# A change to a kernel

A Trainium2 kernel in raw Bass. Each change is traced through the code before it is run; then its result is given, and at the end why.

## The inputs

From the reference program:

~~~python
kernel_name = 'mk_vit_tower_d2_tok_img256_r4_0e9126'
~~~

The reference program's inputs, by name, type and shape:

~~~text
x: float32 [64, 64, 64, 3]
L0_tok_fc0_w: float32 [3, 32]
L0_tok_fc0_b: float32 [32]
L0_tok_ln0_g: float32 [32]
L0_tok_ln0_b: float32 [32]
L0_tok_w1r: float32 [4, 32, 32, 12, 12]
L0_tok_w1i: float32 [4, 32, 32, 12, 12]
L0_tok_w2r: float32 [4, 32, 32, 12, 12]
L0_tok_w2i: float32 [4, 32, 32, 12, 12]
L0_tok_conv_w: float32 [4, 32, 32]
L0_tok_conv_b: float32 [4, 32]
L0_tok_ln_g: float32 [4, 32]
L0_tok_ln_b: float32 [4, 32]
L0_tok_fc1_w: float32 [32, 128]
L0_tok_fc1_b: float32 [128]
L0_tok_fc2_w: float32 [128, 64]
L0_tok_fc2_b: float32 [64]
L0_tok_fc3_w: float32 [64, 1]
L0_tok_fc3_b: float32 [1]
L0_attn_Wqkv: float32 [64, 1536]
L0_attn_bqkv: float32 [1536]
L0_attn_W0: float32 [512, 64]
L0_attn_b0: float32 [64]
L0_ffn_W1: float32 [64, 256]
L0_ffn_b1: float32 [256]
L0_ffn_Wg: float32 [256, 8]
L0_ffn_bg: float32 [8]
L0_ffn_Wd: float32 [8, 256, 64]
L0_ffn_bd: float32 [8, 64]
L1_attn_E: float32 [64, 256]
L1_attn_Dx: float32 [256, 64]
L1_attn_Dy: float32 [256, 64]
L1_ffn_Wg: float32 [64, 8]
L1_ffn_bg: float32 [8]
L1_ffn_bias: float32 [8]
L1_ffn_W1: float32 [8, 64, 128]
L1_ffn_b1: float32 [8, 128]
L1_ffn_W2: float32 [8, 128, 64]
L1_ffn_b2: float32 [8, 64]
~~~

## The kernel

This version passes the check below. Parts that the changes do not touch are left out, as marked.

~~~python
from contextlib import ExitStack
import concourse.bass as bass
from concourse import mybir
import numpy as np
F32 = mybir.dt.float32
I32 = mybir.dt.int32
ALU = mybir.AluOpType
ACT = mybir.ActivationFunctionType
AX = mybir.AxisListType
IMGS, S, CH, CIN = 64, 64, 32, 3
LAYERS, M1, M2 = 4, 12, 12
GROUP, UNITS = 16, 2
GROUPS = IMGS // GROUP
UIMG = GROUP // UNITS
NA, NB = 4, 2
KX = 2 * M1
KQ = M2 // 4
STAGES = LAYERS + 1
NCH = S // 4
UCOLS = S * NA * CH
EPS = 1e-5
AX_EMBED, AX_ROWS, AX_A, AX_B, AX_MIX, AX_C = 1, 4, 4, 2, 3, 4
# ... lines 23 to 31 stand in the diff
CHUNKS_GROUP = STAGES * UNITS * NCH
START = 1
MLP_BLOCKS = NB * S // 8
FC1_GROUP = UNITS * MLP_BLOCKS * 2
FC2_GROUP = FC1_GROUP // 2
FC1, FC2 = 128, 64
TOK_DMAS = 4 * NB
def dft_tables():
    n = np.arange(S)
    ky = np.arange(M2)
    kx = np.concatenate([np.arange(M1), np.arange(S - M1, S)])
    w_ang = 2 * np.pi * np.outer(n, ky) / S
    r_ang = 2 * np.pi * np.outer(n, kx) / S
    fwd_w = np.zeros((NB, S, 2 * NB, 2, M2))
# ... lines 46 to 55 left out
    inv_r = np.zeros((KX, 2, 2, 2, 2, S // 2))
    for d in range(2):
        for j in range(2):
            inv_r[:, 0, d, j, d] = np.cos(r_ang[turn[j]].T)
            inv_r[:, 1, d, j, d] = np.sin(r_ang[turn[j]].T)
# ... lines 61 to 68 left out
    flat = np.zeros((LAYERS, LAYERS, NB, 4, NA))
    for l in range(LAYERS):
# ... lines 71 to 81 left out
    return {
        "t_fwd_w": fwd_w.reshape(128, 96).astype(f), "t_fwd_re": fwd_re.reshape(128, 96).astype(f),
        "t_fwd_im": fwd_im.reshape(128, 96).astype(f), "t_inv_r": inv_r.reshape(96, 128).astype(f),
        "t_inv_w": inv_w.reshape(128, 128).astype(f), "t_ident": ident.astype(f), "t_center": center.astype(f),
        "t_flat": flat.reshape(LAYERS, -1).astype(f), "t_spread": spread.astype(f), "t_mask": mask.reshape(97, 32).astype(f),
    }
def tokenizer(nc, t, tok, named):
    ctx = ExitStack()
    def sb(name, shape):
        return ctx.enter_context(nc.sbuf_tensor(name, shape, F32))
    def sem(name):
        return named.enter_context(nc.semaphore(name))
    with ctx:
        mix_scratch = nc.dram_tensor("mix_scratch", (LAYERS, 128, 4 * M1 * KQ * 2 * CH), F32, kind="Internal").ap()
# ... lines 96 to 103 left out
        MODE = 4 * UIMG
        XC = KX * KQ * 2 * MODE
        xs = sb("xs", [128, XC + MODE])
        HN = NB * M2 * NA
        ys = t_w[:, 768:768 + M1 * HN]
        yn = t_w[:, 768 + M1 * HN:768 + 2 * M1 * HN]
        YC = 2 * 8 * KX * UIMG
        yd = sb("yd", [128, UNITS * YC])
        sq = sb("sq", [128, 2, 512])
        xn = sb("xn", [128, 2, 512])
        ssum = sb("ssum", [128, 4, 16])
        var = sb("var", [128, 4, 16])
        rstd = sb("rstd", [128, 4, 16])
# ... lines 117 to 123 stand in the diff
        inv_r = sb("inv_r", [96, 128])
        inv_w = sb("inv_w", [128, 128])
        biasw = sb("biasw", [128, 2 * CH])
        dc = sb("dc", [128, LAYERS, MODE])
        ident = sb("ident", [128, 128])
        convw = sb("convw", [128, LAYERS, 128])
        gb = sb("gb", [128, 2, STAGES])
        f1w = sb("f1w", [128, FC1])
        f2w = sb("f2w", [128, FC2])
        f3w = sb("f3w", [128, 32])
        fb = sb("fb", [128, 3])
        def xb_of(u):
            return yd[:, u * YC:u * YC + NA * S * CIN]
# ... lines 137 to 144 left out
        aux = [ctx.enter_context(nc.psum_tensor(f"aux{i}", [128, 512], F32)) for i in range(2)]
        wide = [*main, *aux]
        p_sum, p_cent, p_neg = (sem(n) for n in ("p_sum", "p_cent", "p_neg"))
        p_store = [sem(f"p_store{i}") for i in range(4)]
        p_raw = [sem(f"p_raw{i}") for i in range(2)]
        p_zero, p_small, p_pe, p_done, p_bias, p_bstore = (
            sem(n) for n in ("p_zero", "p_small", "p_pe", "p_done", "p_bias", "p_bstore"))
# ... lines 152 to 156 left out
        cload = xs[0:CH, 0:LAYERS * 128]
        cmat = xs[0:CH, 1024:1056]
        braw = ys[0:LAYERS, 0:CH]
        bsum = ys[0:LAYERS, 256:257]
# ... lines 161 to 165 left out
        with nc.Block() as block:
            @block.sync
            def _(sp):
                sp.wait_ge(p_zero, 4)
                loads = [(fwd_w[:, :], t["t_fwd_w"]), (fwd_re[:, :], t["t_fwd_re"]), (fwd_im[:, :], t["t_fwd_im"]),
                         (inv_w[:, :], t["t_inv_w"]), (inv_r[:, :], t["t_inv_r"]), (ident[:, :], t["t_ident"]),
# ... lines 172 to 174 left out
                         (braw, t["L0_tok_conv_b"]), (dc[0:LAYERS, :, :].rearrange("p l n -> p (l n)"), t["t_flat"]),
# ... lines 176 to 178 left out
                for a in range(NA):
                    rows = slice(32 * a, 32 * a + 32)
                    loads.append((cload.rearrange("o (l a c) -> o l a c", l=LAYERS, a=NA)[:, :, a, :],
# ... lines 182 to 184 left out
                    for l in range(LAYERS):
# ... lines 186 to 195 left out
                for n in range(LAYERS):
# ... lines 197 to 206 left out
            def _(dve):
# ... lines 208 to 211 left out
                for j in range(2):
                    dve.memset(aux[j][:, :], 0.0)
# ... lines 214 to 217 left out
                for n in range(LAYERS):
# ... lines 219 to 237 left out
                dve.scalar_tensor_tensor(out=biasw[0:LAYERS, 0:CH], in0=bsum.to_broadcast([LAYERS, CH]), scalar=-1.0 / CH, in1=braw,
# ... lines 239 to 244 left out
                dve.tensor_tensor(embw_of(0).rearrange("p (m o) -> p m o", o=CH),
                                  mask.unsqueeze(2).to_broadcast([97, 32, CH]),
                                  aux[0][0:97, 0:CH].unsqueeze(1).to_broadcast([97, 32, CH]), ALU.mult).then_inc(p_done, 1)
                dve.wait_ge(p_pe, 2)
                for l in range(LAYERS):
                    for a in range(NA):
                        dve.tensor_copy(convw[32 * a:32 * a + 32, l, 32 * a:32 * a + 32],
                                        aux[1][32 * a:32 * a + 32, 32 * l:32 * l + 32])
            @block.scalar
            def _(act):
                def load(n):
                    for q, names in enumerate((("w1r", "w1i"), ("w1i", "w1r"), ("w2r", "w2i"), ("w2i", "w2r"))):
# ... lines 257 to 260 left out
                for n in range(LAYERS):
                    if n + 1 < LAYERS:
# ... lines 263 to 266 left out
                        act.wait_ge(p_cent, 8 * n + 2 * k + 1)
                        for q in (32, 96):
                            v = mixw[q:q + 32, NK * k:NK * k + NK].rearrange("p (n s o) -> p n s o", s=2, o=CH)[:, :, 0, :]
                            act.mul(v, v, -1.0).then_inc(p_neg, 1)
            @block.tensor
            def _(pe):
                pe.wait_ge(p_small, 16 * N_SMALL)
                pe.wait_ge(p_done, 2)
                pe.matmul(aux[0][0:97, 0:CH], spread, ecen, start=True, stop=True).then_inc(p_pe, 1)
                for l in range(LAYERS):
                    mm = pe.matmul(aux[1][:, 32 * l:32 * l + 32], cload[:, 128 * l:128 * l + 128], cmat,
                                   start=True, stop=True)
                mm.then_inc(p_pe, 1)
# ... lines 280 to 285 stand in the diff
        row_free = [sem(f"row_free{i}") for i in range(2)]
        turn_full, turn_free = (sem(n) for n in ("turn_full", "turn_free"))
        mixw_in, xs_zero, y_ready, y_stored = (sem(n) for n in ("mixw_in", "xs_zero", "y_ready", "y_stored"))
        x_in = [sem(f"x_in{u}") for u in range(UNITS)]
        yd_in = [sem(f"yd_in{u}") for u in range(UNITS)]
        fc1_full, g1_done, fc2_full, g2_done, tok_out = (
            sem(n) for n in ("fc1_full", "g1_done", "fc2_full", "g2_done", "tok_out"))
        hv = h[:, :].rearrange("p (u n w) -> p u n w", u=UNITS, w=S)
        pv = pix[:, :].rearrange("p (c a r) -> p c a r", r=S, a=NA)
        zv = zq[:, :].rearrange("p (r a d e i) -> p r a d e i", r=S // 2, a=NA, d=2, e=2)
        tv = t_w[:, :].rearrange("p (j b s k c) -> p j b s k c", j=2, b=NB, s=2, k=M2)
        mv = mixw[:, :].rearrange("p (f s x y n) -> p f s x y n", f=2, s=2, x=M1, y=KQ)
        xv = xs[:, 0:XC].rearrange("p (x n b k a) -> p x n b k a", x=KX, n=2 * KQ, b=NB, k=4)
        yv = ys.rearrange("p (x b k a) -> p x b k a", x=M1, b=NB, a=NA)
        ydv = yd[0:96, :].rearrange("p (u o s n a) -> p u o s n a", u=UNITS, o=CH // 2, s=2, a=NA)
        def tok_of(u):
            return (pix[:, 4096:8192] if u == 0 else zq[:, :]).rearrange("p (k r b w) -> p k r b w", k=8, r=4, b=NB)
        def base_of(g, s, u, l=None):
            if l is not None:
                return (g * CHUNKS_GROUP + l * (UNITS * NCH) + (START + (UNITS + u) * NCH),
                        g * AX_GROUP + l * AX_LAYER + (START + AX_STAGE0 + u * (AX_LAYER // 2)))
            chunks = g * CHUNKS_GROUP + (START + (s * UNITS + u) * NCH)
# ... lines 308 to 314 stand in the diff
            return n + max(0, c - depth + 1)
        def pe_aux(pe, j, n):
            pe.wait_ge(aux_free[j], n)
        def pe_embed(pe, g, u):
            _, n = base_of(g, 0, u)
            pe.wait_ge(x_in[u], (g + 1) * ((UIMG + 1) * 16))
            for j in range(2):
                pe_aux(pe, j, n)
                for i in range(4):
                    o = (4 * j + i) * 96
                    mm = pe.transpose(aux[j][0:96, 128 * i:128 * i + 128], xb_of(u)[:, o:o + 96], ident[:, :])
# ... lines 326 to 352 stand in the diff
                                       embw_of(u)[:, 512 * (c % 2):512 * (c % 2) + 512], start=True, stop=True)
                    else:
                        if c % 2 == 0:
                            for half in range(2):
                                rows = slice(64 * half, 64 * half + 48)
                                pe.wait_ge(main_free, after(m, c + half, 6))
                                pe.matmul(wide[(c + half) % 6][:, :], inv_w[rows, :], zq[rows, 256 * c:256 * c + 512],
                                          start=True, stop=False)
                        for i in range(4):
                            mm = pe.matmul(bank[:, 128 * i:128 * i + 128], h[:, (u * S + 4 * c + i) * 128:(u * S + 4 * c + i) * 128 + 128],
                                           convw[:, layer, :] if l is None else convw[:, bass.ds(layer, 1), :], start=False, stop=(i == 3))
                    mm.then_inc(main_full, 1)
                if LAG <= c < NCH + LAG:
                    d = c - LAG
                    pe.wait_ge(main_free, m + d + 1)
                    pe.wait_ge(tp_free, after(m, d, 1 if turns else 2))
                    for i in range(4):
                        mm = pe.transpose(tp[0 if turns else d % 2][:, 128 * i:128 * i + 128], xn[:, d % 2, 128 * i:128 * i + 128],
                                          ident[:, :])
                    mm.then_inc(tp_full, 1)
                if turns and c > LAG:
                    d = c - LAG - 1
                    pe.wait_ge(tp_free, m + d + 1)
                    pe.wait_ge(turn_free, after(turn_of(g, u, l), d, 1))
                    for i in range(4):
# ... lines 378 to 385 stand in the diff
                rows = (g * UNITS + u) * AX_ROWS + START
                for k in range(4 * AX_ROWS):
                    j, first = k % 2, k % 4 < 2
                    if first:
                        pe_aux(pe, j, n + k // 4)
                    else:
                        pe.wait_ge(row_free[j], rows + k // 4)
                    for i in range(4):
                        mm = pe.transpose((aux if first else tp)[j][:, 128 * i:128 * i + 128],
                                          h[:, (u * S + 4 * k + i) * 128:(u * S + 4 * k + i) * 128 + 128], ident[:, :])
                    mm.then_inc(aux_full[j] if first else row_full[j], 1)
                n = n + AX_ROWS
                for j in range(2):
# ... lines 399 to 405 stand in the diff
                pe_aux(pe, j, n + k // 2)
                for i in range(8):
                    mm = pe.matmul(aux[j][:, 48 * i:48 * i + 96],
                                   pv[:, c0 + i, 2 * ap:2 * ap + 2, :].rearrange("p a r -> p (a r)"),
                                   fwd_w[:, :], start=True, stop=True, skip_group_check=True)
                mm.then_inc(aux_full[j], 1)
            n = n + AX_A
            for j in range(2):
                pe.wait_ge(aux_free[j], n)
            if u == 0:
                pe.wait_ge(mixw_in, (g * LAYERS + (0 if s == 0 else (l + 1)) + 1) * 16)
            for k in range(2 * AX_B):
                j, ap, b = k % 2, k // 2, k % 2
                pe_aux(pe, j, n + k // 2)
                for y in range(KQ):
                    for part, table in enumerate((fwd_re, fwd_im)):
                        mm = pe.matmul(aux[j][:, 96 * y:96 * y + 96], tv[:, ap, b, part, 4 * y:4 * y + 4].rearrange("p k c -> p (k c)"),
                                       table[:, :], start=(part == 0), stop=(part == 1), skip_group_check=True)
                mm.then_inc(aux_full[j], 1)
            n = n + AX_B
            for j in range(2):
                pe.wait_ge(aux_free[j], n)
            for k in range(2 * AX_MIX):
                j, y, x0 = k % 2, k // 2, M1 // 2 * (k % 2)
                pe_aux(pe, j, n + k // 2)
                for x in range(M1 // 2):
                    for part in range(2):
                        for half in range(2):
                            at = (((half * M1 + x0 + x) * KQ + y) * 2 + part) * MODE
                            flat = k == 0 and x == 0 and half == 0
                            mm = pe.matmul(aux[j][64 * half:64 * half + 64, MODE * x:MODE * x + 2 * MODE],
                                           mv[:, half, part, x0 + x, y, :], xs[:, at:at + 2 * MODE],
                                           start=(part == 0), stop=(part == 1 and not flat), skip_group_check=True)
                    if k == 0 and x == 0:
                        mm = pe.matmul(aux[j][0:64, 0:MODE], biasw[:, :],
                                       dc[:, 0, :] if s == 0 else dc[:, bass.ds(l + 1, 1), :].rearrange("p l n -> p (l n)"), start=False, stop=True, skip_group_check=True)
                mm.then_inc(aux_full[j], 1)
# ... lines 443 to 449 left out
        def mlp_base(g, u):
            return (g * AX_GROUP + (START + AX_GROUP - (UNITS - u) * AX_MLP),
                    g * FC1_GROUP + (START + u * (FC1_GROUP // 2)),
                    g * FC2_GROUP + (START + u * (FC2_GROUP // 2)))
        def pe_mlp(pe, g, u):
            n, f1, f2 = mlp_base(g, u)
            if u == 0:
                pe.wait_ge(main_free, g * CHUNKS_GROUP + (START + CHUNKS_GROUP))
                pe.wait_ge(tp_free, g * CHUNKS_GROUP + (START + CHUNKS_GROUP))
            hb = h[:, :].rearrange("p (u k n) -> p u k n", u=UNITS, n=512)
            for k in range(MLP_BLOCKS + 2):
# ... lines 461 to 478 left out
                if k >= 3 and k % 2:
                    d = k - 2
                    j = d // 2 % 2
                    pe_aux(pe, j, n + d // 4)
                    pe.wait_ge(g2_done, f2 + d + 1)
                    for i in range(4):
                        mm = pe.matmul(aux[j][32 * i:32 * i + 32, :], f3w[:, :], g2_of(d - 1 + i // 2)[:, i % 2, :],
                                       start=True, stop=True)
                    mm.then_inc(aux_full[j], 1)
        def copy(eng, j, out, in_):
            return eng.tensor_copy(out, in_) if j == 0 else eng.copy(out, in_)
        def drain_embed(eng, j, g, u):
            _, n = base_of(g, 0, u)
            if u == 0:
# ... lines 493 to 505 stand in the diff
            if s == 0:
                n = n + AX_EMBED
                for k in range(j, 4 * AX_ROWS, 2):
                    first = k % 4 < 2
                    if first:
                        eng.wait_ge(aux_full[j], n + (k // 4 + 1))
                    else:
                        eng.wait_ge(row_full[j], (g * UNITS + u) * AX_ROWS + (START + k // 4 + 1))
                    copy(eng, j, pv[:, :, :, 4 * k:4 * k + 4].rearrange("p c a r -> p a c r"),
# ... lines 515 to 522 stand in the diff
                eng.wait_ge(aux_full[j], n + (k // 2 + 1))
                out = tv[:, ap, :, :, :, c0:c0 + 8].rearrange("p b s k c -> p (b s k) c")
                copy(eng, j, out, aux[j][:, 0:384].rearrange("p (c n) -> p n c", c=8)).then_inc(aux_free[j], 1)
            n = n + AX_A
            for k in range(j, 2 * AX_B, 2):
                ap, b = k // 2, k % 2
                eng.wait_ge(aux_full[j], n + (k // 2 + 1))
                for ky in range(4):
                    rows = slice(32 * ky, 32 * ky + 32)
                    out = xv[rows, :, :, b, ky, 2 * ap:2 * ap + 2].rearrange("p x n a -> p n a x")
                    ins = copy(eng, j, out, aux[j][rows, 0:288].rearrange("p (n a x) -> p n a x", n=2 * KQ, a=2))
                ins.then_inc(aux_free[j], 1)
            n = n + AX_B
            for k in range(j, 2 * AX_MIX, 2):
                y, x0 = k // 2, M1 // 2 * (k % 2)
                eng.wait_ge(aux_full[j], n + (k // 2 + 1))
                copy(eng, j, yv[:, x0:x0 + M1 // 2, :, 4 * y:4 * y + 4, :].rearrange("p x b k a -> p (x b) (k a)"),
                     aux[j][:, 0:192].rearrange("p (m z) -> p m z", z=4 * NA)).then_inc(aux_free[j], 1)
            if j == 0:
                eng.wait_ge(aux_free[0], n + AX_MIX)
                eng.wait_ge(aux_free[1], n + AX_MIX)
                eng.tensor_scalar(yn, ys, -1.0, None, ALU.mult).then_inc(y_ready, 1)
        def dve_newton(dve, m, c):
            v, y, w = (x[:, 2:4, :].rearrange("p k n -> p (k n)") for x in (var, rstd, newton_w))
            done = (m - START) * NEWTON_OPS + (START + (c // 4) * 4 * NEWTON_OPS)
            dve.wait_ge(red_done, m + c + 1)
            dve.tensor_scalar(v, ssum[:, 2:4, :].rearrange("p k n -> p (k n)"), EPS / CUBIC ** 2, None, ALU.add).then_inc(newton, 4)
            dve.wait_ge(main_free, after(m, c, 4))
            dve.wait_ge(newton, done + 4)
            dve.tensor_scalar(y.bitcast(I32), v.bitcast(I32), -0.5, float(0x5f3759df), ALU.mult, ALU.add).then_inc(newton, 4)
            dve.wait_ge(newton, done + 8)
            dve.tensor_tensor(w, y, y, ALU.mult).then_inc(newton, 4)
            dve.wait_ge(newton, done + 12)
            dve.tensor_tensor(w, w, v, ALU.mult).then_inc(newton, 4)
            dve.wait_ge(newton, done + 16)
            dve.scalar_tensor_tensor(out=w, in0=w, scalar=-10 / 3, in1=w, op0=ALU.add, op1=ALU.mult).then_inc(newton, 4)
            dve.wait_ge(newton, done + 20)
            dve.scalar_tensor_tensor(out=y, in0=w, scalar=5.0, in1=y, op0=ALU.add, op1=ALU.mult).then_inc(newton, 4)
            dve.wait_ge(newton, done + 24)
            dve.scalar_tensor_tensor(out=w, in0=y, scalar=-0.5 * CUBIC ** 2, in1=y, op0=ALU.mult, op1=ALU.mult).then_inc(newton, 4)
            dve.wait_ge(newton, done + 28)
            dve.tensor_tensor(w, w, v, ALU.mult).then_inc(newton, 4)
            dve.wait_ge(newton, done + 32)
            dve.scalar_tensor_tensor(out=y, in0=w, scalar=1.5, in1=y, op0=ALU.add, op1=ALU.mult).then_inc(newton, 4)
        def wait_rstd(dve, m, c):
            if c % 4 < 2:
# ... lines 569 to 575 stand in the diff
                dve.wait_ge(tp_full, after(m, d, 2))
                dve.tensor_tensor(xn[:, d % 2, :].rearrange("p (n c) -> p n c", c=CH),
                                  wide[d % 6][:, :].rearrange("p (n c) -> p n c", c=CH),
                                  rstd[:, d % 4, :].unsqueeze(2).to_broadcast([128, 16, CH]),
                                  ALU.mult).then_inc(main_free, 1)
            for c in range(NCH):
                dve.wait_ge(sq_full, m + c + 1)
                if c >= 4:
                    wait_rstd(dve, m, c - 4)
                dve.tensor_reduce(ssum[:, c % 4, :], sq[:, c % 2, :].rearrange("p (n c) -> p n c", c=CH), AX.X,
                                  ALU.add).then_inc(red_done, 1)
                if c >= 3:
                    scale(c - 3)
                if c % 4 == 3:
# ... lines 590 to 596 stand in the diff
            turns = l is not None
            for c in range(NCH + LAG + (1 if turns else 0)):
                if c < NCH:
                    act.wait_ge(main_full, m + c + 1)
                    act.wait_ge(red_done, after(m, c, 2))
                    act.activation(sq[:, c % 2, :], wide[c % 6][:, :], ACT.Square,
                                   scale=CH ** -0.5 / (CUBIC if c % 4 >= 2 else 1)).then_inc(sq_full, 1)
                if LAG <= c < NCH + LAG:
                    d = c - LAG
                    act.wait_ge(p_small, 16 * N_SMALL)
                    act.wait_ge(tp_full, m + d + 1)
                    bank = tp[0 if turns else d % 2]
                    if s == 0:
                        out = hv[:, u, :, 4 * d:4 * d + 4].rearrange("p n w -> p w n")
                        in_ = bank[:, :].rearrange("p (w n) -> p w n", w=4)
                    else:
                        out, in_ = h[:, (u * NCH + d) * 512:(u * NCH + d) * 512 + 512], bank[:, :]
                    act.activation(out, in_, fn,
                                   bias=gb[:, 1, stage:stage + 1] if l is None else gb[:, 1, bass.ds(stage, 1)],
                                   scale=gb[:, 0, stage:stage + 1] if l is None else gb[:, 0, bass.ds(stage, 1)]).then_inc(tp_free, 1)
                if turns and c > LAG:
                    d = c - LAG - 1
# ... lines 619 to 624 stand in the diff
                if c % 4 < 2:
                    pool.wait_ge(red_done, m + c + 1)
                    pool.tensor_tensor(var[:, c % 4, :], ssum[:, c % 4, :], eps[:, :], ALU.add).then_inc(var_done, 2)
                    pool.wait_ge(var_done, m + 4 * (c // 4) + 2 * (c % 4 + 1))
                    pool.wait_ge(main_free, after(m, c, 4))
                    pool.tensor_tensor(rstd[:, c % 4, :], var[:, c % 4, :], mhalf[:, :], ALU.pow).then_inc(rstd_done, 2)
        def act_mlp(act, g, u):
            n, f1, f2 = mlp_base(g, u)
            for k in range(MLP_BLOCKS + 1):
                if k < MLP_BLOCKS:
                    for q in range(2):
                        act.wait_ge(fc1_full, f1 + 2 * k + q + 1)
                        act.activation(g1_of(k)[:, 2 * q:2 * q + 2, :].rearrange("p j n -> p (j n)"), main2[q][:, :], ACT.Gelu,
                                       bias=fb[:, 0:1]).then_inc(g1_done, 1)
# ... lines 639 to 643 left out
        def dve_mlp(dve, g, u):
            n = g * AX_GROUP + (START + AX_GROUP - (UNITS - u) * AX_MLP)
            for k in range(2 * AX_MLP):
                j = k % 2
                dve.wait_ge(aux_full[j], n + (k // 2 + 1))
                dve.tensor_scalar(tok_of(u)[:, k].rearrange("p r b w -> p (r b w)"), aux[j][:, :], fb[:, 2:3], None,
                                  ALU.add).then_inc(aux_free[j], 1)
# ... lines 651 to 657 left out
        def sp_spectrum(sp, g, s, u, l):
            fwd = (g * (LAYERS * UNITS) + (0 if s == 0 else l * UNITS + UNITS) + u)
            sp.wait_ge(y_ready, fwd + 1)
            for half in range(2):
                for ro, ri, src in ((0, 0, ys), (0, 1, yn), (1, 0, ys), (1, 1, ys)):
                    part = ri if ro == 0 else 1 - ri
                    rows = 64 * half + 32 * part
                    dst = y_scratch[u].rearrange("(f x r o s m) -> f r s o x m", f=2, x=M1, r=2, o=CH, s=2)[half, ri, ro]
                    sp.dma_start(dst, src[rows:rows + 32, :].rearrange("o (x m) -> o x m", x=M1)).then_inc(y_stored, 16)
            sp.wait_ge(y_stored, fwd * 128 + 144)
            sp.dma_start(yd[0:96, u * YC:(u + 1) * YC], y_scratch[u].rearrange("(p n) -> p n", p=96)).then_inc(yd_in[u], 16)
        def sp_mixw(sp, layer):
            sp.dma_start(mixw[:, :], mix_scratch[bass.ds(layer, 1)].rearrange("a p n -> (a p) n")).then_inc(mixw_in, 16)
        def sp_tok(sp, g, u):
            n = g * AX_GROUP + (START + AX_GROUP - (UNITS - u) * AX_MLP)
            for j in range(2):
                sp.wait_ge(aux_free[j], n + AX_MLP)
            for q in range(4):
                for b in range(NB):
                    k2, ap = q // 2, q % 2
                    img = g * GROUP + (u * UIMG + b * NA + 2 * ap)
                    sp.dma_start(tok[bass.ds(img, 2)].rearrange("i (k q r) w -> q i k r w", q=2, r=4)[k2],
                                 tok_of(u)[32 * q:32 * q + 2, :, :, b, :]).then_inc(tok_out, 16)
        def program(eng, embed, layer, last, mlp):
            with eng.Fori(0, GROUPS) as g:
                embed(g)
                with eng.Fori(0, LAYERS - 1) as l:
                    layer(g, l)
                last(g)
                mlp(g)
        with nc.Block() as block:
            @block.tensor
# ... lines 690 to 707 stand in the diff
                program(pe, embed, layer, last, mlp)
            def drains(eng, j, main_of, mlp_of):
# ... lines 710 to 726 stand in the diff
                program(eng, embed, layer, last, mlp)
# ... lines 728 to 734 stand in the diff
                drains(dve, 0, dve_main, dve_mlp)
            @block.scalar
            def _(act):
                for k in range(4):
                    act.wait_ge(p_store[k], 64 * LAYERS)
                act.dma_start(mixw[:, :], mix_scratch[0]).then_inc(mixw_in, 16)
                act.wait_ge(xs_zero, 1)
                drains(act, 1, act_main, act_mlp)
            @block.gpsimd
            def _(pool):
                def one(s):
                    def f(g, l=None):
                        for u in range(UNITS):
                            pool_main(pool, g, s, u, l)
                    return f
                program(pool, one(0), one(1), one(LAYERS), lambda g: None)
            @block.sync
            def _(sp):
                sp.dma_start(start_scratch[0:1, :], eps[0:1, :]).then_inc(y_stored, 16)
                sp.dma_start(start_scratch[1:2, :], eps[0:1, :]).then_inc(tok_out, 16)
                with sp.Fori(0, GROUPS) as g:
                    sp.wait_ge(main_full, g * CHUNKS_GROUP + START)
# ... lines 757 to 760 left out
                    with sp.Fori(0, LAYERS - 1) as l:
# ... lines 762 to 769 left out
                sp.wait_ge(mixw_in, (GROUPS * LAYERS + 1) * 16)
N_SMALL = 16 + NA * (1 + 2 + 2 * LAYERS + 1) + 4
# ... lines 772 to 792 left out
def blocks(nc, t, tok, out, named):
    ctx = ExitStack()
    def sb(name, shape):
        return ctx.enter_context(nc.sbuf_tensor(name, shape, F32))
    def sems(tag, *names):
        return [named.enter_context(nc.semaphore(f"{tag}_{n}")) for n in names]
    with ctx:
# ... lines 800 to 892 left out
        def normalise(call, src, dst, residual=None, transpose=None):
# ... lines 894 to 898 left out
            with nc.Block() as block:
                @block.vector
                def _(dve):
                    for k in range(parts + 2):
# ... lines 903 to 913 left out
                        if k >= 2:
# ... lines 915 to 919 left out
                            if residual is not None:
                                dve.wait_ge(s_out, p0 + k - 1)
                                dve.tensor_tensor(residual[:, i, :], residual[:, i, :], dst[:, i, :], ALU.add).then_inc(s_add, 1)
                    if transpose is not None:
# ... lines 924 to 927 left out
                def _(act):
# ... lines 929 to 932 left out
                    if transpose is not None:
                        for k in range(1, NT // 4, 2):
                            act.wait_ge(s_t, t0 + k + 1)
                            act.copy(zt[0:64, 512 * k:512 * k + 512], ps[k][0:64, :]).then_inc(s_ev, 1)
# ... lines 937 to 944 left out
                if transpose is not None:
# ... lines 946 to 953 left out
        def project(pe, bank, section, hp, r0):
            first = section * TOK + r0
            for seg in range(3):
# ... lines 957 to 960 left out
                mm = pe.matmul(bank[:, at:at + 3 * (m1 - m0 - 1) + 1:3], wqkv[:, w:w + 128], zt[:, m0:m1],
                               start=True, stop=True, skip_group_check=True)
# ... lines 963 to 966 left out
        with nc.Block() as block:
            @block.tensor
            def _(pe):
                for n, (sec, hp, r) in enumerate(jobs):
# ... lines 971 to 980 left out
            def _(act):
                for n in range(1, len(jobs), 2):
                    sec, hp, r = jobs[n]
                    act.wait_ge(a_full, n + 1)
                    act.copy(qk[:, sec, hp, r:r + 512], ps[n % 8][:, :]).then_inc(a_e1, 1)
# ... lines 986 to 1053 left out
        with nc.Block() as block:
# ... lines 1055 to 1073 left out
            def _(act):
                for c in range(NCK):
                    for hp in range(HP):
# ... lines 1077 to 1079 left out
                        act.copy(vt[:, c % 2, hp, :], ps[hp][:, :]).then_inc(v_sb, 1)
# ... lines 1081 to 1118 left out
        def combine(dve, s_y, banks, bias, weights, s_b, s_w, s_r, s_a):
            def half(n, at, width=512):
# ... lines 1121 to 1123 left out
            for n in range(NT + 3):
                if n < NT:
# ... lines 1126 to 1128 left out
                    dve.tensor_tensor(half(n, 12288), banks[n % 4][:, :], bias, ALU.add).then_inc(s_b, 1)
                if 1 <= n <= NT:
# ... lines 1131 to 1134 left out
                    dve.tensor_tensor(half(d, 12800).rearrange("p (e d) -> p e d", d=D),
                                      half(d, 12288).rearrange("p (e d) -> p e d", d=D),
                                      weights[:, NE * d:NE * d + NE].unsqueeze(2).to_broadcast([128, NE, D]),
                                      ALU.mult).then_inc(s_w, 1)
                if 2 <= n <= NT + 1:
# ... lines 1140 to 1143 left out
                    dve.tensor_reduce(summed(d), half(d, 12800).rearrange("p (e d) -> p d e", d=D), AX.X, ALU.add).then_inc(s_r, 1)
# ... lines 1145 to 1216 left out
        with nc.Block() as block:
# ... lines 1218 to 1234 left out
            def _(act):
# ... lines 1236 to 1238 left out
                for c in range(8):
                    act.wait_ge(r_rf, c + 1)
                    act.copy(rb[:, 512 * c:512 * c + 512], ps[4 + c % 4][:, :]).then_inc(r_rs, 1)
# ... lines 1242 to 1303 left out
        with nc.Block() as block:
# ... lines 1305 to 1329 left out
            def _(act):
                for n in range(NT // 4):
                    act.wait_ge(y_v, n + 1)
                    act.copy(z[:, 4 * n:4 * n + 4, :],
# ... lines 1334 to 1340 left out
        with nc.Block() as block:
            @block.tensor
            def _(pe):
# ... lines 1344 to 1351 left out
                for c in range(NCK + 1):
# ... lines 1353 to 1359 left out
                    if c >= 1:
                        for i in range(4):
# ... lines 1362 to 1365 left out
                            for e in range(NE):
                                w = PADN if e < NE - 1 else D
                                mm = pe.matmul(ps[4 + n % 4][:, D * e:D * e + w], eh[:, (c - 1) % 2, e, 128 * i:128 * i + 128],
                                               x2[:, :, :].rearrange("p e d -> p (e d)")[:, D * e:D * e + w],
                                               start=True, stop=True, skip_group_check=True)
# ... lines 1371 to 1448 left out
~~~

## The check

Each version is built for the chip and then run in the instruction-level simulator with its race detector on. The run must end, and the outputs must be finite and agree with the reference within bounds. A version can fail by a data race, a semaphore race, a deadlock, NaN or inf, wrong values, a read of memory that it has not written, or a refusal by the build. The simulator fills memory that was never written with NaN and refuses most reads of bytes that still belong to an earlier tile.

## Change 1, to the kernel above

~~~diff
--- before.py
+++ after.py
@@ -23,9 +23,8 @@
 AX_FWD = AX_A + AX_B + AX_MIX
 AX_MLP = 4
 AX_STAGE0 = UNITS * (AX_EMBED + AX_ROWS + AX_FWD)
-AX_LAYER = UNITS * (AX_C + AX_FWD)
-AX_LAST = UNITS * AX_C
-AX_GROUP = AX_STAGE0 + (LAYERS - 1) * AX_LAYER + AX_LAST + UNITS * AX_MLP
+AX_LAYER = UNITS * AX_FWD
+AX_GROUP = AX_STAGE0 + (LAYERS - 1) * AX_LAYER + UNITS * AX_MLP
 NEWTON_OPS = 9
 LAG = 5
 CUBIC = 3 / 8
@@ -117,7 +116,7 @@
         mhalf = sb("mhalf", [128, 16])
         eps = sb("eps", [128, 16])
         newton_w = sb("newton_w", [128, 4, 16])
-        start = sb("start", [1, 24])
+        start = sb("start", [1, 28])
         fwd_w = sb("fwd_w", [128, 96])
         fwd_re = sb("fwd_re", [128, 96])
         fwd_im = sb("fwd_im", [128, 96])
@@ -280,6 +279,8 @@
         main_full, main_free, sq_full, red_done, var_done, rstd_done, newton, tp_full, tp_free = (
             sem(n) for n in ("main_full", "main_free", "sq_full", "red_done", "var_done", "rstd_done", "newton",
                                   "tp_full", "tp_free"))
+        inv_full = [sem(f"inv_full{i}") for i in range(2)]
+        inv_free = [sem(f"inv_free{i}") for i in range(2)]
         aux_full = [sem(f"aux_full{i}") for i in range(2)]
         aux_free = [sem(f"aux_free{i}") for i in range(2)]
         row_full = [sem(f"row_full{i}") for i in range(2)]
@@ -308,7 +309,11 @@
             if s == 0:
                 return chunks, g * AX_GROUP + (START + u * (AX_STAGE0 // 2))
             done = AX_STAGE0 + (s - 1) * AX_LAYER
-            return chunks, g * AX_GROUP + (START + done + u * (AX_C if s == LAYERS else AX_LAYER // 2))
+            return chunks, g * AX_GROUP + (START + done + (0 if s == LAYERS else u * (AX_LAYER // 2)))
+        def inv_of(g, u, stage):
+            return g * (LAYERS * UNITS * AX_C) + stage * (UNITS * AX_C) + (START + u * AX_C)
+        def inv_banks(c):
+            return {NCH - 1: (0,), NCH: (1,), NCH + 1: (2,), NCH + 2: (3,), NCH + 3: (4, 5), NCH + 4: (6, 7)}.get(c, ())
         def turn_of(g, u, l):
             return g * ((LAYERS - 1) * UNITS * NCH) + l * (UNITS * NCH) + (START + u * NCH)
         def after(n, c, depth):
@@ -326,27 +331,32 @@
                 mm.then_inc(aux_full[j], 1)
             for j in range(2):
                 pe.wait_ge(aux_free[j], n + 1)
-        def pe_inverse(pe, g, s, u, l):
-            _, n = base_of(g, s, u, l)
-            stage = l if l is not None else s - 1
-            pe.wait_ge(yd_in[u], (g * LAYERS + stage + 1) * 16)
-            for k in range(2 * AX_C):
-                j, a, e = k % 2, k // 2, k % 2
-                pe_aux(pe, j, n + k // 2)
-                for i in range(8):
-                    for half in range(2):
-                        mm = pe.matmul(aux[j][64 * half:64 * half + 48, 64 * i:64 * i + 64], ydv[:, u, 8 * e + i, :, :, a].rearrange("p s n -> p (s n)"),
-                                       inv_r[:, 64 * half:64 * half + 64], start=True, stop=True, skip_group_check=True)
-                mm.then_inc(aux_full[j], 1)
-            for j in range(2):
-                pe.wait_ge(aux_free[j], n + AX_C)
-        def pe_main(pe, g, s, u, l):
-            m, _ = base_of(g, s, u, l)
+        def pe_inverse(pe, g, u, stage, m, k):
+            j, a, e = k % 2, k // 2, k % 2
+            n = inv_of(g, u, stage)
+            if k == 0:
+                pe.wait_ge(yd_in[u], g * (LAYERS * 16) + stage * 16 + 16)
+                pe.wait_ge(main_free, m + 12)
+            pe.wait_ge(inv_free[j], n + k // 2)
+            for i in range(8):
+                for half in range(2):
+                    mm = pe.matmul(aux[j][64 * half:64 * half + 48, 64 * i:64 * i + 64], ydv[:, u, 8 * e + i, :, :, a].rearrange("p s n -> p (s n)"),
+                                   inv_r[:, 64 * half:64 * half + 64], start=True, stop=True, skip_group_check=True)
+            mm.then_inc(inv_full[j], 1)
+        AUX_AT = {4: 0}
+        def pe_main(pe, g, s, u, l, nxt):
+            m, n = base_of(g, s, u, l)
             layer = l if l is not None else s - 1
             turns = l is not None
+            if s > 0:
+                for j in range(2):
+                    pe.wait_ge(inv_free[j], inv_of(g, u, layer) + AX_C)
             for c in range(NCH + LAG + (1 if turns else 0)):
                 if c < NCH:
                     bank = wide[c % 6]
+                    if s > 0 and c in AUX_AT:
+                        for j in range(2):
+                            pe.wait_ge(aux_free[j], n - AUX_AT[c])
                     if s == 0:
                         pe.wait_ge(main_free, after(m, c, 6))
                         mm = pe.matmul(bank[:, :], xt_of(u)[:, 128 * (c // 2):128 * (c // 2) + 128],
@@ -378,8 +388,14 @@
                         mm = pe.transpose(tp[1][:, 128 * i:128 * i + 128],
                                           h[:, (u * S + 4 * d + i) * 128:(u * S + 4 * d + i) * 128 + 128], ident[:, :])
                     mm.then_inc(turn_full, 1)
-        def pe_forward(pe, g, s, u, l):
+                if nxt is not None:
+                    for k in inv_banks(c):
+                        pe_inverse(pe, g, *nxt, m, k)
+        def pe_forward(pe, g, s, u, l, nxt):
             m, n = base_of(g, s, u, l)
+            if nxt is not None:
+                for j in range(2):
+                    pe.wait_ge(inv_free[j], inv_of(g, *nxt) + AX_C)
             if s == 0:
                 n = n + AX_EMBED
                 pe.wait_ge(tp_free, m + NCH)
@@ -399,7 +415,6 @@
                     pe.wait_ge(aux_free[j], n)
                     pe.wait_ge(row_free[j], rows + AX_ROWS)
             else:
-                n = n + AX_C
                 pe.wait_ge(turn_free, turn_of(g, u, l) + NCH)
             for k in range(2 * AX_A):
                 j, ap, c0 = k % 2, k // 4, 8 * (k % 4)
@@ -493,13 +508,12 @@
                 eng.wait_ge(tok_out, g * (UNITS * TOK_DMAS * 16) + 16)
             eng.wait_ge(aux_full[j], n + 1)
             copy(eng, j, xt_of(u)[0:96, 512 * j:512 * j + 512], aux[j][0:96, :]).then_inc(aux_free[j], 1)
-        def drain_inverse(eng, j, g, s, u, l):
-            _, n = base_of(g, s, u, l)
-            for k in range(j, 2 * AX_C, 2):
-                a, e = k // 2, k % 2
-                eng.wait_ge(aux_full[j], n + (k // 2 + 1))
-                copy(eng, j, zv[0:112, :, a, :, e, :],
-                     aux[j][0:112, :].rearrange("p (i d r) -> p r d i", i=8, d=2)).then_inc(aux_free[j], 1)
+        def drain_inverse(eng, j, g, u, stage, k):
+            n = inv_of(g, u, stage)
+            a, e = k // 2, k % 2
+            eng.wait_ge(inv_full[j], n + (k // 2 + 1))
+            copy(eng, j, zv[0:112, :, a, :, e, :],
+                 aux[j][0:112, :].rearrange("p (i d r) -> p r d i", i=8, d=2)).then_inc(inv_free[j], 1)
         def drain_forward(eng, j, g, s, u, l):
             _, n = base_of(g, s, u, l)
             fwd = (g * (LAYERS * UNITS) + (0 if s == 0 else l * UNITS + UNITS) + u)
@@ -515,8 +529,6 @@
                          (aux if first else tp)[j][:, :].rearrange("p (r a c) -> p a c r", r=4, a=NA)).then_inc(
                              aux_free[j] if first else row_free[j], 1)
                 n = n + AX_ROWS
-            else:
-                n = n + AX_C
             eng.wait_ge(y_stored, fwd * 128 + 16)
             for k in range(j, 2 * AX_A, 2):
                 ap, c0 = k // 4, 8 * (k % 4)
@@ -569,7 +581,7 @@
                 dve.wait_ge(rstd_done, m + 4 * (c // 4) + 2 * (c % 4 + 1))
             else:
                 dve.wait_ge(newton, (m - START) * NEWTON_OPS + (START + (c // 4 + 1) * 4 * NEWTON_OPS))
-        def dve_main(dve, g, s, u, l):
+        def dve_main(dve, g, s, u, l, nxt):
             m, _ = base_of(g, s, u, l)
             def scale(d):
                 wait_rstd(dve, m, d)
@@ -590,7 +602,11 @@
                     dve_newton(dve, m, c)
             for d in range(NCH - 3, NCH):
                 scale(d)
-        def act_main(act, g, s, u, l):
+                if nxt is not None:
+                    drain_inverse(dve, 0, g, *nxt, 2 * (d - NCH + 3))
+            if nxt is not None:
+                drain_inverse(dve, 0, g, *nxt, 6)
+        def act_main(act, g, s, u, l, nxt):
             m, _ = base_of(g, s, u, l)
             stage = l + 1 if l is not None else s
             fn = ACT.Identity if s in (0, LAYERS) else ACT.Gelu
@@ -619,6 +635,12 @@
                     act.wait_ge(turn_full, turn_of(g, u, l) + d + 1)
                     act.copy(pv[:, :, :, 4 * d:4 * d + 4].rearrange("p c a r -> p a c r"),
                              tp[1][:, :].rearrange("p (r a c) -> p a c r", r=4, a=NA)).then_inc(turn_free, 1)
+                if nxt is not None:
+                    for k in inv_banks(c - 1):
+                        if k % 2:
+                            drain_inverse(act, 1, g, *nxt, k)
+            if nxt is not None and not turns:
+                drain_inverse(act, 1, g, *nxt, 7)
         def pool_main(pool, g, s, u, l):
             m, _ = base_of(g, s, u, l)
             for c in range(NCH):
@@ -690,18 +712,18 @@
             def _(pe):
                 def embed(g):
                     for u in range(UNITS):
+                        nxt = (0, 0) if u == 1 else None
                         pe_embed(pe, g, u)
-                        pe_main(pe, g, 0, u, None)
-                        pe_forward(pe, g, 0, u, None)
+                        pe_main(pe, g, 0, u, None, nxt)
+                        pe_forward(pe, g, 0, u, None, nxt)
                 def layer(g, l):
                     for u in range(UNITS):
-                        pe_inverse(pe, g, 1, u, l)
-                        pe_main(pe, g, 1, u, l)
-                        pe_forward(pe, g, 1, u, l)
+                        nxt = (1, l) if u == 0 else (0, l + 1)
+                        pe_main(pe, g, 1, u, l, nxt)
+                        pe_forward(pe, g, 1, u, l, nxt)
                 def last(g):
                     for u in range(UNITS):
-                        pe_inverse(pe, g, LAYERS, u, None)
-                        pe_main(pe, g, LAYERS, u, None)
+                        pe_main(pe, g, LAYERS, u, None, (1, LAYERS - 1) if u == 0 else None)
                 def mlp(g):
                     for u in range(UNITS):
                         pe_mlp(pe, g, u)
@@ -710,17 +732,15 @@
                 def embed(g):
                     for u in range(UNITS):
                         drain_embed(eng, j, g, u)
-                        main_of(eng, g, 0, u, None)
+                        main_of(eng, g, 0, u, None, (0, 0) if u == 1 else None)
                         drain_forward(eng, j, g, 0, u, None)
                 def layer(g, l):
                     for u in range(UNITS):
-                        drain_inverse(eng, j, g, 1, u, l)
-                        main_of(eng, g, 1, u, l)
+                        main_of(eng, g, 1, u, l, (1, l) if u == 0 else (0, l + 1))
                         drain_forward(eng, j, g, 1, u, l)
                 def last(g):
                     for u in range(UNITS):
-                        drain_inverse(eng, j, g, LAYERS, u, None)
-                        main_of(eng, g, LAYERS, u, None)
+                        main_of(eng, g, LAYERS, u, None, (1, LAYERS - 1) if u == 0 else None)
                 def mlp(g):
                     for u in range(UNITS):
                         mlp_of(eng, g, u)
@@ -728,7 +748,7 @@
             @block.vector
             def _(dve):
                 dve.memset(xs[:, :], 0.0).then_inc(xs_zero, 1)
-                for i, counter in enumerate((*aux_full, *aux_free, *row_full, *row_free, turn_full, turn_free, main_full, main_free, sq_full, red_done, var_done, rstd_done, newton,
+                for i, counter in enumerate((*aux_full, *aux_free, *inv_full, *inv_free, *row_full, *row_free, turn_full, turn_free, main_full, main_free, sq_full, red_done, var_done, rstd_done, newton,
                                              tp_full, tp_free, fc1_full, g1_done, fc2_full, g2_done)):
                     dve.memset(start[:, i:i + 1], 0.0).then_inc(counter, START)
                 dve.wait_ge(xs_zero, 1)
~~~

### Trace

1. Hunks in order.
- Constants: AX_LAYER, AX_LAST and AX_GROUP lose AX_C; the `aux_free`/`aux_full` bases move.
- `start` grows from 24 to 28 columns.
- Four semaphores appear: `inv_full[0..1]`, `inv_free[0..1]`.
- `base_of` for s == LAYERS; new `inv_of`, `inv_banks`.
- `pe_inverse` becomes a single step k, called from the tail of the preceding unit's `pe_main`; `AUX_AT` wait at c == 4.
- `pe_forward` gains an `inv_free` wait and loses `n + AX_C`.
- `drain_inverse` becomes one step; DVE runs k = 0,2,4,6, ACT runs k = 1,3,5,7.
- Callers pass `nxt`. Buffers: aux[0..1] (which are wide[4], wide[5]), `zq`, `yd`.

2. Start counters. The tuple holds aux 4, inv 4, row 4, turn 2, then main_full to newton 7, tp 2, MLP 4: 27 columns, within 28. `inv_full` precedes `inv_free` in the DVE memsets, and PE's first step waits `inv_free[j] >= START` before it increments `inv_full`. The START increments therefore come before any PE increment, and each later increment has one source: PE for `inv_full`, DVE for `inv_free[0]`, ACT for `inv_free[1]`.

3. Inverse counting. Order of inversions: embed u=1 gives (0,0); layer l u=0 gives (1,l); layer l u=1 gives (0,l+1); last u=0 gives (1,3). `inv_of` is 32g + 8·stage + START + 4u, so the sequence of bases is 1, 5, 9, 13, ..., 29, then 33 in the next group. Each inversion adds four per bank. The consumer `pe_main` waits `inv_of(g, u, layer) + AX_C`: layer 0 u=0 waits 5, last u=1 waits 24+1+4+4 = 33. These match.

4. aux counting. Embed uses 1+4+9 per unit (AX_STAGE0 = 28), a layer unit uses 9, the last stage none, MLP 4 per unit. `base_of` for layer l, u: START + 28 + 18l + 9u. For last, both units give START + 28 + 54, right as no aux use lies between them. `mlp_base` u=0 gives START + AX_GROUP − 8 = START + 82. Agreement. `pe_forward` and `drain_forward` both drop AX_C in the layer branch.

5. Is aux free when inverse k=0 writes it? Chunks 10 and 11 are the last ones on wide[4] and wide[5]; 12 to 15 use wide[0..3]. Step k=0 waits `main_free >= m + 12`, which `scale(11)` reaches. That scale needs rstd, which needs the reduction of sq, so ACT's Square of chunk 11 is also done. No PSUM conflict there, and chunk 15's preload, issued at c=14, sits in wide[3].

6. And when the next main writes wide[4]? At entry, `inv_free` for both banks is waited to the end of the inversion. At c == 4, before the preload of 4 and 5, both `aux_free[j] >= n` are waited. Chunks 0 to 3 touch main banks only, guarded by `main_free >= after(m, c, 6)`. Odd c has its preload and wait at c−1. For s == 0, `pe_embed` waits n+1. The forward waits `inv_free` before its own aux writes.

7. Now zq: drains of the next unit overwrite what the current main reads. The last read is at c=14: `zq[rows, 3584:4096]`. Inverse k=0 is issued in the c=15 iteration, later on the same queue. The Trainium skill's TensorE page says MATMULs start and complete in program order, only LDWEIGHTS being pulled ahead. Here lhsT is `inv_w` and zq is the moving operand, so it is read by the MATMUL. `inv_full` therefore implies those reads are over. For s == 0, if `xt_of` (definition left out) lies in zq it would be a stationary read for chunk 15, whose own matmul at c=15 also precedes k=0.

8. Does the token output still hold zq? Both DVE and ACT wait `tok_out` at embed u=0 for all stores of earlier groups, before the embed u=1 drains. Closed. The two drain engines write different `e` columns of zq.

9. Deadlock with turns, NCH = 16, LAG = 5. PE c=15: transposes d=10, then k=0 needs `scale(11)`, which DVE does at its c=14 with `tp_full >= m+10`, met by d=9 at PE c=14. c=16: d=11 needs `main_free` m+12 and `tp_free` m+11 (ACT iteration 15); k=1 then runs. DVE `scale(12)` needs tp_full m+11; `scale(13)` needs m+12, met at PE c=16; then drain 0, whose `inv_full` came at c=15.

10. c=17: d=12 needs m+13, then k=2 waits drain 0. c=18: d=13 needs `scale(13)` and ACT iteration 17, which after its turn copy drains k=1; k=3 waits that drain. c=19: d=14 needs `scale(14)`, which follows drain 0 and needs m+13, met. k=4 waits drain 2, after `scale(14)`; k=5 waits drain 3, ACT iteration 19, whose inputs `tp_full` m+15 and turn 13 PE issued before k=4. c=20: d=15 needs `scale(15)`, with tp_full m+14 met; k=6 waits drain 4; k=7 waits drain 5, ACT iteration 20, whose transposes precede it.

11. Tail. With turns, c reaches 21, and ACT's `inv_banks(20)` = (6,7) drains 7. Without turns, c stops at 20, k=6,7 are still issued, and the line `drain_inverse(act, 1, g, *nxt, 7)` follows the loop. DVE drains 6 after its loop. Every k is produced and drained once.

12. Does `yd_in` arrive? (0,0) needs the spectrum of embed u=0, whose `y_ready` precedes embed u=1's main. (0,l+1) needs layer l u=0's forward, one unit earlier. (1,l) needs the previous stage's u=1. The new dependence is that SP stores u=0's spectrum before waiting on u=1; SP's call order is left out, but `sp_spectrum` waits only its own counts and `fwd` rises with u. The count g·64 + 16·stage + 16 equals the old one.

13. Overwrite of yd: the next spectrum for unit u waits `y_ready` from that unit's forward, after its main, after `inv_free`. The x load waits all `main_full` of earlier groups, which PE emits after the last inverse (1,3). Closed.

14. Stale lanes: the drain reads aux rows 0 to 111; rows 48 to 63 hold main chunk data, finite, and land in zq rows that `rows = slice(64 * half, 64 * half + 48)` never reads. Operands are unchanged in form: DVE and ACT read PSUM fp32 and write SBUF.

15. Weighing. No fault found. The riskiest new access is the drain into `zq` beside the running main; `if nxt is not None: for k in inv_banks(c)`, first non-empty at NCH − 1, puts the producing matmul after the last read. Residual risk lies in unseen SP lines that might use the aux counts, and in the total of semaphores. The forecast is a pass.

Verdict before the run: it passes the check (chance of passing: 83 in 100).

### Result

The version passed the check. It also gave the right result on a Trainium2 chip.

## Why change 1 passed

A near version failed with a data race:

~~~text
PsumBankConflict: PSUM bank conflict (core 0): PE WRITE(aux0) and the earlier DVE READ(aux0) both use PSUM bank 6, partitions 0-31, and nothing orders them: the earlier instruction is DVE instruction #288 and engine PE is only synchronized with DVE instructions through #287.
Prior Instruction I-5439 : DVE TensorCopy wait:S[aux_full0]>=R[DVE_tmp_5436] out=[dt.float32@t_w_set+800:[[3072, 128], [48, 12], [1, 16]]] in=[dt.float32@aux0_set:[[512, 128], [1, 192]]]  update:S[aux_free0]++1
[cut]
~~~

From that version to this one:

~~~diff
--- before.py
+++ after.py
@@ -344,6 +344,7 @@
                                    inv_r[:, 64 * half:64 * half + 64], start=True, stop=True, skip_group_check=True)
             mm.then_inc(inv_full[j], 1)
+        AUX_AT = {4: 0}
         def pe_main(pe, g, s, u, l, nxt):
-            m, _ = base_of(g, s, u, l)
+            m, n = base_of(g, s, u, l)
             layer = l if l is not None else s - 1
             turns = l is not None
@@ -354,4 +355,7 @@
                 if c < NCH:
                     bank = wide[c % 6]
+                    if s > 0 and c in AUX_AT:
+                        for j in range(2):
+                            pe.wait_ge(aux_free[j], n - AUX_AT[c])
                     if s == 0:
                         pe.wait_ge(main_free, after(m, c, 6))
~~~

The easiest break was aux0 and aux1, which are also `wide[4]` and `wide[5]`. Before the change, `pe_inverse` stood between a forward and the next main, and its `pe_aux` waits held PE until the forward's drains were done. Moved into the preceding main, the inverse finishes before that forward, so the entry wait on `inv_free` says nothing about the mix drains. Neither does `main_free` at `after(m, 4, 6)`, which equals m and is already met.

The near version lacked `pe.wait_ge(aux_free[j], n - AUX_AT[c])`. Its message shows a DVE copy of aux0 to `t_w_set+800`: 768 + 32, so y = 2, x0 = 0, the k = 4 mix drain, DVE's last. The PE write is not named. Likely it is the chunk 4 preload with `inv_w`, PE's next write to that bank.

Here `AUX_AT = {4: 0}` waits for n, the count of all earlier uses that `aux_free` counts: g * AX_GROUP plus START + 28 + 18l + 9u in a layer, or plus START + 82 in the last stage. The wait precedes the preloads of chunks 4 and 5.

The deciding rule is in the message and on the Trainium skill's PSUM page: two engines on one bank and quadrant need an order. The code shows which wait supplies it.

The trace in hindsight. The forecast was right. Step 6 decided it, quoting the c == 4 wait on both `aux_free[j] >= n`; step 4 supplied the counts behind it, 28, 9 per unit and 82, which recount correctly. 

Step 15 ranked the `zq` drain as riskiest, while the near run broke at the bank reuse that step 6 closed. Steps 7 and 12 rested partly on left-out lines, the place of `xt_of` and SP's call order; the pass settles both for the simulated run, as it does the semaphore total doubted in step 15.

To carry over. When a stage that shares PSUM banks is moved earlier, list the waits that went with it and check that the next writer of those banks still waits for the last drain now in front of it.
